# Seeding the recurrent sums in PSUM from the scalar engine, with a half of the input share in each of the two partial sums

A Trainium2 kernel in raw Bass, reviewed for correctness before it was run.

## The reference

~~~python
import numpy as np
import jax
import jax.numpy as jnp
def _softmax(x, axis=-1):
    return jax.nn.softmax(x, axis=axis)
def _gelu(x):
    return jax.nn.gelu(x, approximate=True)
def _silu(x):
    return jax.nn.silu(x)
def _sigmoid(x):
    return jax.nn.sigmoid(x)
def _layernorm(x, axis=-1, eps=1e-05):
    m = jnp.mean(x, axis=axis, keepdims=True)
    v = jnp.var(x, axis=axis, keepdims=True)
    return (x - m) / jnp.sqrt(v + eps)
def _scatter_add(tgt, idx, src, axis=0):
    return tgt.at[idx].add(src)
def _segment_sum(src, seg, n):
    return jax.ops.segment_sum(src, seg, n)
kernel_name = 'mk_cond_resid_d4_seqx_r2_c4d35f'
def setup_inputs(seed: int=0):
    np.random.seed(seed)
    _w = jnp.asarray
    def _rec_inputs():
        import jax
        import jax.numpy as jnp
        _rk = jax.random.key(seed)
        x = -0.000125 + 0.9999 * jax.random.normal(jax.random.fold_in(_rk, 1), (16, 512, 512), jnp.float32)
        _lenS = 512 - jax.random.randint(jax.random.fold_in(_rk, 7), (16,), 0, max(1, 512 // 4) + 1, jnp.int32)
        _lenS2 = 512 - jax.random.randint(jax.random.fold_in(_rk, 8), (16,), 0, max(1, 512 // 4) + 1, jnp.int32)
        cond_1024 = 0.00782532 + 1.00527 * jax.random.normal(jax.random.fold_in(_rk, 11), (16, 512), jnp.float32)
        return (x, cond_1024)
    x, cond_1024 = _rec_inputs()
    def _L0_cond_setup():
        import jax, jax.numpy as jnp
        import numpy as np
        INV_SQRT2 = 0.7071067811865476
        key = jax.random.key(seed)
        k1, k2, k3, k4 = jax.random.split(key, 4)
        B, N, d = (8, 2048, 512)
        scale = 1.0 / np.sqrt(d)
        return {'v': jax.random.normal(k1, (B, N, d), dtype=jnp.float32), 'q_pool': jax.random.normal(k2, (B, d), dtype=jnp.float32), 'W1': jax.random.normal(k3, (d, d), dtype=jnp.float32) * scale, 'b1': jnp.zeros((d,), dtype=jnp.float32), 'W2': jax.random.normal(k4, (d, d), dtype=jnp.float32) * scale, 'b2': jnp.zeros((d,), dtype=jnp.float32)}
    _L0_cond_all = _L0_cond_setup()
    _L0_cond_in = {k: v for k, v in _L0_cond_all.items() if k in ('W1', 'b1', 'W2', 'b2')}
    del _L0_cond_all
    def _L1_cond_setup():
        import jax, jax.numpy as jnp
        import numpy as np
        import math
        N, T, D, H = (128, 256, 512, 512)
        key = jax.random.key(seed)
        k1, k2, k3, k4 = jax.random.split(key, 4)
        x = jax.random.normal(k1, (N, T, D), dtype=jnp.float32)
        h0 = jax.random.normal(k2, (N, H), dtype=jnp.float32)
        Wx = jax.random.normal(k3, (D, H), dtype=jnp.float32) / math.sqrt(D)
        Wh = jax.random.normal(k4, (H, H), dtype=jnp.float32) / math.sqrt(H)
        b = jnp.zeros((H,), dtype=jnp.float32)
        return {'x': x, 'h0': h0, 'Wx': Wx, 'Wh': Wh, 'b': b}
    _L1_cond_all = _L1_cond_setup()
    _L1_cond_in = {k: v for k, v in _L1_cond_all.items() if k in ('Wx', 'Wh', 'b')}
    del _L1_cond_all
    def _L2_cond_setup():
        import jax, jax.numpy as jnp
        import numpy as np
        EPS = 1e-08
        key = jax.random.key(seed)
        ks = jax.random.split(key, 8)
        B, S, D, H = (8, 1024, 512, 512)
        scale = 1.0 / np.sqrt(D)
        return {'input_seq': jax.random.normal(ks[0], (B, S, D), dtype=jnp.float32), 'initial_hidden': jax.random.normal(ks[1], (B, H), dtype=jnp.float32), 'W_f': jax.random.normal(ks[2], (H, D), dtype=jnp.float32) * scale, 'b_f': jnp.zeros((H,), dtype=jnp.float32), 'W_i': jax.random.normal(ks[3], (H, D), dtype=jnp.float32) * scale, 'b_i': jnp.zeros((H,), dtype=jnp.float32), 'W_h': jax.random.normal(ks[4], (H, D), dtype=jnp.float32) * scale, 'b_h': jnp.zeros((H,), dtype=jnp.float32)}
    _L2_cond_all = _L2_cond_setup()
    _L2_cond_in = {k: v for k, v in _L2_cond_all.items() if k in ('W_f', 'b_f', 'W_i', 'b_i', 'W_h', 'b_h')}
    del _L2_cond_all
    def _L3_cond_setup():
        import jax, jax.numpy as jnp
        import numpy as np
        B, T, D = (128, 32, 512)
        ADA, INTER, RANK = (512, 512, 8)
        LN_EPS = 1e-05
        def _layernorm(x, g, b):
            mu = jnp.mean(x, axis=-1, keepdims=True)
            var = jnp.var(x, axis=-1, keepdims=True)
            return (x - mu) * jax.lax.rsqrt(var + LN_EPS) * g + b
        key = jax.random.key(seed)
        ks = jax.random.split(key, 9)
        return {'x': jax.random.normal(ks[0], (B, T, D), dtype=jnp.float32), 'ada_emb': jax.random.normal(ks[1], (B, ADA), dtype=jnp.float32), 'base_layer': jax.random.normal(ks[2], (D, D), dtype=jnp.float32), 'w1': jax.random.normal(ks[3], (ADA, INTER), dtype=jnp.float32) * 0.02, 'b1': jnp.zeros((INTER,), dtype=jnp.float32), 'w2': jax.random.normal(ks[4], (INTER, 2 * D * RANK), dtype=jnp.float32) * 0.02, 'b2': jnp.zeros((2 * D * RANK,), dtype=jnp.float32), 'ln_g': jnp.ones((ADA,), dtype=jnp.float32), 'ln_b': jnp.zeros((ADA,), dtype=jnp.float32)}
    _L3_cond_all = _L3_cond_setup()
    _L3_cond_in = {k: v for k, v in _L3_cond_all.items() if k in ('base_layer', 'w1', 'b1', 'w2', 'b2', 'ln_g', 'ln_b')}
    del _L3_cond_all
    return {'x': x, 'cond_1024': cond_1024, 'L0_cond_W1': _L0_cond_in['W1'], 'L0_cond_b1': _L0_cond_in['b1'], 'L0_cond_W2': _L0_cond_in['W2'], 'L0_cond_b2': _L0_cond_in['b2'], 'L1_cond_Wx': _L1_cond_in['Wx'], 'L1_cond_Wh': _L1_cond_in['Wh'], 'L1_cond_b': _L1_cond_in['b'], 'L2_cond_W_f': _L2_cond_in['W_f'], 'L2_cond_b_f': _L2_cond_in['b_f'], 'L2_cond_W_i': _L2_cond_in['W_i'], 'L2_cond_b_i': _L2_cond_in['b_i'], 'L2_cond_W_h': _L2_cond_in['W_h'], 'L2_cond_b_h': _L2_cond_in['b_h'], 'L3_cond_base_layer': _L3_cond_in['base_layer'], 'L3_cond_w1': _L3_cond_in['w1'], 'L3_cond_b1': _L3_cond_in['b1'], 'L3_cond_w2': _L3_cond_in['w2'], 'L3_cond_b2': _L3_cond_in['b2'], 'L3_cond_ln_g': _L3_cond_in['ln_g'], 'L3_cond_ln_b': _L3_cond_in['ln_b']}
def reference(x, cond_1024, L0_cond_W1, L0_cond_b1, L0_cond_W2, L0_cond_b2, L1_cond_Wx, L1_cond_Wh, L1_cond_b, L2_cond_W_f, L2_cond_b_f, L2_cond_W_i, L2_cond_b_i, L2_cond_W_h, L2_cond_b_h, L3_cond_base_layer, L3_cond_w1, L3_cond_b1, L3_cond_w2, L3_cond_b2, L3_cond_ln_g, L3_cond_ln_b):
    import jax
    import jax.numpy as jnp
    def _L0_cond_ref(v, q_pool, W1, b1, W2, b2):
        import jax, jax.numpy as jnp
        import numpy as np
        INV_SQRT2 = 0.7071067811865476
        B, N, d = v.shape
        h = jax.nn.silu(q_pool @ W1.T + b1)
        gate = jax.nn.sigmoid(h @ W2.T + b2)[:, None, :]
        levels = int(np.log2(N))
        a = v
        details = []
        for _ in range(levels):
            e, o = (a[:, 0::2], a[:, 1::2])
            details.append((e - o) * INV_SQRT2)
            a = (e + o) * INV_SQRT2
        a = a * gate
        for dc in reversed(details):
            dc = dc * gate
            e = (a + dc) * INV_SQRT2
            o = (a - dc) * INV_SQRT2
            n = e.shape[1]
            a = jnp.stack([e, o], axis=2).reshape(B, 2 * n, d)
        return v + a
    def _L1_cond_ref(x, h0, Wx, Wh, b):
        import jax, jax.numpy as jnp
        import numpy as np
        import math
        N, T, D, H = (128, 256, 512, 512)
        xw = jnp.einsum('ntd,dh->nth', x, Wx) + b
        def step(h_prev, xw_t):
            h_next = jnp.tanh(xw_t + h_prev @ Wh)
            return (h_next, h_next)
        _, hs = jax.lax.scan(step, h0, jnp.swapaxes(xw, 0, 1))
        return jnp.swapaxes(hs, 0, 1)
    def _L2_cond_ref(input_seq, initial_hidden, W_f, b_f, W_i, b_i, W_h, b_h):
        import jax, jax.numpy as jnp
        import numpy as np
        EPS = 1e-08
        forget_gate = jax.nn.sigmoid(jnp.einsum('bsd,hd->bsh', input_seq, W_f) + b_f)
        input_gate = jax.nn.sigmoid(jnp.einsum('bsd,hd->bsh', input_seq, W_i) + b_i)
        gate_sum = forget_gate + input_gate + EPS
        forget_norm = forget_gate / gate_sum
        input_norm = input_gate / gate_sum
        candidate = jnp.einsum('bsd,hd->bsh', input_seq, W_h) + b_h
        new_info = input_norm * candidate
        log_ret = jnp.log(forget_norm + EPS)
        log_cumprod = jnp.cumsum(log_ret, axis=1)
        B, _, H = log_cumprod.shape
        padded = jnp.concatenate([jnp.zeros((B, 1, H), dtype=log_cumprod.dtype), log_cumprod], axis=1)
        scaling = jnp.exp(log_cumprod[:, -1:, :] - padded[:, :-1, :])
        hidden = jnp.cumsum(scaling * new_info, axis=1)
        hidden = hidden + jnp.exp(log_cumprod) * initial_hidden[:, None, :]
        return hidden
    def _L3_cond_ref(x, ada_emb, base_layer, w1, b1, w2, b2, ln_g, ln_b):
        import jax, jax.numpy as jnp
        import numpy as np
        B, T, D = (128, 32, 512)
        ADA, INTER, RANK = (512, 512, 8)
        LN_EPS = 1e-05
        def _layernorm(x, g, b):
            mu = jnp.mean(x, axis=-1, keepdims=True)
            var = jnp.var(x, axis=-1, keepdims=True)
            return (x - mu) * jax.lax.rsqrt(var + LN_EPS) * g + b
        b, t, d = x.shape
        ae = _layernorm(ada_emb, ln_g, ln_b)
        h = jax.nn.gelu(ae @ w1 + b1, approximate=False)
        xw = h @ w2 + b2
        x_a, x_b = jnp.split(xw, 2, axis=-1)
        x_a = x_a.reshape(b, d, RANK)
        x_b = x_b.reshape(b, d, RANK)
        layer = base_layer[None, :, :] + jnp.einsum('bdr,bkr->bdk', x_a, x_b)
        out = jnp.einsum('btc,bco->bto', x, layer)
        return x + out
    x = x + _L0_cond_ref(x, cond_1024, L0_cond_W1, L0_cond_b1, L0_cond_W2, L0_cond_b2)
    x = x + _L1_cond_ref(x, cond_1024, L1_cond_Wx, L1_cond_Wh, L1_cond_b)
    x = x + _L2_cond_ref(x, cond_1024, L2_cond_W_f, L2_cond_b_f, L2_cond_W_i, L2_cond_b_i, L2_cond_W_h, L2_cond_b_h)
    x = x + _L3_cond_ref(x, cond_1024, L3_cond_base_layer, L3_cond_w1, L3_cond_b1, L3_cond_w2, L3_cond_b2, L3_cond_ln_g, L3_cond_ln_b)
    return x
_drawn_inputs = setup_inputs
def setup_inputs(seed=0):
    import zlib
    import numpy as np
    out = dict(_drawn_inputs(seed))
    spreads = {'L0_cond_b1': (0.0, 0.8),
     'L0_cond_b2': (0.0, 0.8),
     'L1_cond_b': (0.0, 0.487),
     'L2_cond_b_f': (0.0, 0.8),
     'L2_cond_b_i': (0.0, 0.8),
     'L2_cond_b_h': (0.0, 0.8),
     'L3_cond_b1': (0.0, 0.507),
     'L3_cond_b2': (0.0, 0.1),
     'L3_cond_ln_g': (1.0, 0.6),
     'L3_cond_ln_b': (0.0, 0.8)}
    factors = {'L2_cond_W_f': 6.925, 'L2_cond_W_i': 7.051, 'L2_cond_W_h': 4.689}
    for name, (base, spread) in spreads.items():
        noise = np.random.default_rng([zlib.crc32(name.encode()), seed]).standard_normal(out[name].shape)
        drawn = base * np.exp(spread * noise) if base else spread * noise
        out[name] = jnp.asarray(drawn.astype(out[name].dtype))
    for name, factor in factors.items():
        out[name] = (out[name] * factor).astype(out[name].dtype)
    return out
~~~

## The kernel before

This version passed the check below.

Parts that the change does not touch are left out, as marked.

~~~python
import itertools
from contextlib import ExitStack
import concourse.bass as bass
from concourse import mybir
P = 128
B, T, D = 16, 512, 512
C = D // P
TS = 32
NBLK = T // TS
TOK = B * TS
RANK = 8
PADB = 32
PAIR = 2 * RANK
EPS2 = 1e-8
XT = 5
KINDS = "xfic"
TOP, LOW = 2.0 ** 113, 2.0 ** -14
WMIN, XMIN = 2.0 ** -100, 2.0 ** -7
LN_EPS = 1e-5
PIECES = 8
PW = TOK // PIECES
OCT = 8
RING = 2
SEG = TS + 1
HALF = B // 2
NT = T // P
F32, F32R, F16, BF16, I32 = mybir.dt.float32, mybir.dt.float32r, mybir.dt.float16, mybir.dt.bfloat16, mybir.dt.int32
ALU, ACT, AX = mybir.AluOpType, mybir.ActivationFunctionType, mybir.AxisListType
QUOTA = 6
GM = 3 * C
CARRIED = 10
GROUPS = [("x", 0), ("x", 1), ("x", 2), ("x", 3), ("f", 0), ("i", 0), ("f", 1), ("i", 1), ("c", 0), ("f", 2), ("i", 2), ("c", 1),
          ("f", 3), ("i", 3), ("c", 2), ("c", 3)]
LAST_GROUPS = [(k, m) for m in range(C) for k in "fi"] + [("c", m) for m in range(C)]
ACT_WORK = {1: [("x2h", 0), ("x2h", 1)], 2: [("x2h", 2), ("x2h", 3)], 3: [("x", 0), ("g", 3)], 4: [("x", 1)], 6: [("x", 2)], 8: [("x", 3)],
            10: [("f", 0)], 12: [("i", 0)], 13: [("x1h", 0)], 14: [("f", 1)], 16: [("i", 1)], 17: [("x1h", 1)], 19: [("g", 0)], 20: [("f", 2)],
            21: [("x1h", 2)], 22: [("i", 2)], 23: [("g", 1)], 25: [("x1h", 3)], 26: [("f", 3)], 28: [("i", 3)], 29: [("g", 2)]}
DVE_EARLY = {0: [("r", 3, 6)], 2: [("k", 1, 0)], 4: [("k", 1, 1)], 5: [("k", 2, 0)], 6: [("k", 2, 1)], 7: [("k", 3, 0)], 8: [("k", 3, 1)],
             11: [("zr", 0)], 14: [("r", 0, 0)], 15: [("r", 0, 3)], 16: [("r", 0, 6)], 18: [("r", 1, 0)], 19: [("r", 1, 3)], 20: [("r", 1, 6)],
             22: [("k", 0, 0)], 24: [("r", 2, 0)], 25: [("r", 2, 2)], 26: [("r", 2, 5)], 28: [("k", 0, 1)], 30: [("r", 3, 0)], 31: [("r", 3, 3)]}
DVE_LATE = {0: [("r", 3, 7), ("a", 1)], 1: [("n", 2)], 2: [("p", 1, 0)], 3: [("n", 3)], 4: [("p", 1, 1)], 5: [("p", 2, 0)], 6: [("p", 2, 1)],
# ... lines 42 to 46 left out
AHEAD = 4
JOINED = 5
# ... lines 49 to 61 left out
ACT_LAST = moved_up(ACT_WORK, "fig")
DVE_EARLY_LAST, DVE_LATE_LAST = (moved_up(t, ("x1", "s", "r", "n", "p", "k")) for t in (DVE_EARLY, DVE_LATE))
UNITS = {3 + (9 * u + 4) // 5: u for u in range(4 * C)}
X_FIRST = 6
X_COUNT = [0 if t < X_FIRST or t in UNITS else 5 if t in (6, 10, 15, 19) else 4 for t in range(30)]
X_CUTS = list(itertools.accumulate(X_COUNT, initial=0))
X_DONE = [next(t for t in range(len(X_COUNT)) if X_CUTS[t + 1] >= GM * (m + 1)) for m in range(C)]
ACT_FIRST = {2: [("x1h1", 0)], 3: [("x1h1", 1)], 4: [("x1h1", 2)], 5: [("x1h1", 3)], 12: [("x", 0)],
# ... lines 70 to 72 left out
ACT_SECOND = {0: [("w", 9), ("u", 10)], 1: [("up0", 0), ("x2h", 0)], 2: [("up0", 1), ("x2h", 1)], 3: [("x", 0), ("up0", 2)], 4: [("x", 1), ("x2h", 2)],
# ... lines 74 to 76 left out
BOUND_FIRST, BOUND_C, BOUND_STEP = 15, 30, 11
DVE_FIRST_EARLY = {BOUND_FIRST: [("zr", 0)], BOUND_C: [("zr", 1)]}
DVE_FIRST_LATE = {1: [("x11", 0), ("aw", 0, 0)], 2: [("hgT",), ("x11", 1)], 3: [("x11", 2), ("aw", 0, 1)], 4: [("x11", 3), ("aw", 0, 2)],
# ... lines 80 to 86 left out
SLOTS = B * C
SUMS = C * 2 * B
def build(nc, a, out):
    with ExitStack() as ctx:
        def sb(name, shape, dt=F32):
            return ctx.enter_context(nc.sbuf_tensor(name, shape, dt))
        def ps(name, shape):
            return ctx.enter_context(nc.psum_tensor(name, shape, F32))
        def sem(name):
            return ctx.enter_context(nc.semaphore(name))
        x2_d, g_d, n_d = (nc.dram_tensor(s, [B, P, C, T], F32, kind="Internal").ap() for s in ("x2_d", "g_d", "n_d"))
        xa_d = nc.dram_tensor("xa_d", [RANK, B, D], F32, kind="Internal").ap()
        xb_d = nc.dram_tensor("xb_d", [B, RANK, D], F32, kind="Internal").ap()
        xs_d = nc.dram_tensor("xs_d", [B, 2, RANK, D], F32, kind="Internal").ap()
# ... lines 101 to 106 left out
        with ExitStack() as early:
            x3h0, x3l0, x3h1, x3l1 = (early.enter_context(nc.sbuf_tensor(s, [P, C, TOK], F32R)) for s in ("x3h0", "x3l0", "x3h1", "x3l1"))
# ... lines 109 to 111 left out
        with ExitStack() as early:
            late1, late2 = (early.enter_context(nc.sbuf_tensor(f"late{e}", [P, C, D], F32)) for e in (1, 2))
        x1hi, x1lo = sb("x1hi", [P, C, TOK], F32R), sb("x1lo", [P, C, TOK], F32R)
        x1h, x1l = sb("x1h", [P, C, TOK], F16), sb("x1l", [P, C, TOK], F16)
        with ExitStack() as early:
            stage1, stage2 = (early.enter_context(nc.sbuf_tensor(f"stage{e}", [P, C, D], F32)) for e in (1, 2))
# ... lines 118 to 121 left out
        with ExitStack() as early:
            c2s = early.enter_context(nc.sbuf_tensor("c2s", [P, C, D], F32))
        gst = sb("gst", [P, C, B, SEG])
        nst = sb("nst", [P, 2, TOK])
        with ExitStack() as early:
            rawi = early.enter_context(nc.sbuf_tensor("rawi", [P, C, D], F32))
        with ExitStack() as early:
            row = early.enter_context(nc.sbuf_tensor("row", [1, 3, D], F32))
            cent = early.enter_context(nc.sbuf_tensor("cent", [B, D], F32))
# ... lines 131 to 138 left out
        warm = sb("warm", [P, 1])
        three, amax = sb("three", [P, P], BF16), sb("amax", [P, 9, 5], BF16)
        total, inv, sup = sb("total", [P, 7]), sb("inv", [P, C + NBLK]), sb("sup", [P, C + NBLK])
        ratio, gscale, cbias, cwide, itok = (sb("ratio", [P, NBLK]), sb("gscale", [P, NBLK, C]), sb("cbias", [P, NBLK, C]), sb("cwide", [P, C]),
                                             sb("itok", [P, NT]))
        xa = sb("xa", [P, C, B, PAIR])
        xar = sb("xar", [P, D])
        aeT, hT, hgT = (sb(s, [P, C, PADB]) for s in ("aeT", "hT", "hgT"))
        stat, ones = sb("stat", [B, 4]), sb("ones", [1, P])
        ae, scale = sb("ae", [B, D]), sb("scale", [B, B])
        sg, hg, zs = (sb(s, [P, P]) for s in ("sg", "hg", "zs"))
        recb, aux, spare, konst = ps("recb", [P, TOK]), ps("aux", [P, TOK]), ps("spare", [P, TOK]), ps("konst", [P, TOK])
        bank = [ps(f"bank{i}", [P, TOK]) for i in range(4)]
        sums = [recb[:, e * SUMS:(e + 1) * SUMS].rearrange("p (c a b) -> p c a b", c=C, a=2) for e in range(2)]
        turned = recb[:, 2 * P:3 * P]
        halves = recb[:, 2 * P:2 * P + 2]
        by_batch = turned.rearrange("p (c b) -> p c b", c=C)[:, :, 0:B]
        peak, spread = recb[0:1, 3 * P:4 * P], recb[:, C * 2 * B:C * 2 * B + 4]
        z, z3 = aux[:, 0:P], spare[:, 0:P]
        cols = spare[:, P:P + C * B].rearrange("p (c b) -> p c b", c=C)
        xat = aux[:].rearrange("p (c r b) -> p c r b", c=C, r=RANK)
        lrp = [aux, spare]
        hps, gate2, gate2s = (konst[:, e * C * B:(e + 1) * C * B].rearrange("p (c b) -> p c b", c=C) for e in range(3))
        bounds = recb[:, 3 * P:4 * P]
        fps = aux[:]
        pz = spare[:, 0:HALF * SEG]
        w1T, w2T, w1h, wx, wh = stage1[:], chunked(xw[1]), xt[2][:], xt[4][:], gates[:, 0:C]
        raw = {"x": wx, "f": xt[3][:], "i": rawi[:], "c": xt[4][:]}
        ring = [flat(stage2[:]), flat(stage1[:]), flat(gates[:, 0:C])]
        lr = [rbuf[:, e, :].rearrange("p (r d) -> p r d", r=RANK) for e in range(2)]
        crow = xar[0:B, :]
# ... lines 170 to 181 left out
        xbs = [xbt[:, q, :] for q in range(2)]
        yp = [recb[:, 0:P], turned]
        obank = bank + [spare]
        def quarter(b, t):
            return obank[(NT * b + t) % len(obank)]
        (d_cond, d_w1, d_w2, d_wh, d_rows, d_crow, d_h1, d_bias, d_c2, d_f, d_i, d_c) = (
            sem("p_" + s) for s in "d_cond d_w1 d_w2 d_wh d_rows d_crow d_h1 d_bias d_c2 d_f d_i d_c".split())
        d_wx = [sem(f"p_d_wx{k}") for k in range(C)]
        d_raw = {"f": d_f, "i": d_i, "c": d_c}
        s_am, s_bd, s_ws, s_up, s_hx, s_tok = (sem("v_" + s) for s in "s_am s_bd s_ws s_up s_hx s_tok".split())
        d_ring, d_lr = [sem(f"p_d_ring{e}") for e in range(3)], [sem(f"p_d_lr{e}") for e in range(2)]
        (s_id, s_one, s_cols, s_colsT, s_z, s_zc, s_v, s_sg, s_turn, s_turned, s_ln, s_ae, s_mx, s_amx, s_wh, s_bc, s_wxh, s_wxl, s_w3h, s_w3l,
         s_hyp, s_lr) = (
            sem("p_" + s) for s in ("s_id s_one s_cols s_colsT s_z s_zc s_v s_sg s_turn s_turned s_ln s_ae s_mx s_amx s_wh s_bc s_wxh s_wxl s_w3h s_w3l "
                                    "s_hyp s_lr").split())
        (s_x1, s_x1h, s_x1l, s_xp, s_xw, s_rec, s_halves, s_pre, s_h, s_hb, s_hs, s_x2, s_x2h, s_x2l, s_lowd, s_f, s_i, s_c, s_fs, s_is, s_gs, s_r, s_fr,
         s_in, s_g, s_n, s_zero, s_car, s_P, s_X) = (
            sem("r_" + s) for s in ("s_x1 s_x1h s_x1l s_xp s_xw s_rec s_halves s_pre s_h s_hb s_hs s_x2 s_x2h s_x2l s_lowd s_f s_i s_c s_fs s_is s_gs s_r s_fr "
                                    "s_in s_g s_n s_zero s_car s_P s_X").split())
        d_x, d_g, d_X = ([sem(f"r_d_{s}{m}") for m in range(C)] for s in ("x", "g", "X"))
        d_n = [sem(f"r_d_n{e}") for e in range(2)]
        d_xar, d_xb, d_xs, d_base, s_xat, s_xah, s_xal, s_xbh, s_xbl, s_b2, s_bh, s_bl = (
            sem("b_" + s) for s in "d_xar d_xb d_xs d_base s_xat s_xah s_xal s_xbh s_xbl s_b2 s_bh s_bl".split())
        d_e = {k: [sem(f"t_d_e{k}{q}") for q in range(2)] for k in "gnx"}
        d_t = {k: [[sem(f"t_d_{k}{q}{h}") for h in range(2)] for q in range(2)] for k in "gnx"}
        d_xbs, d_out = [sem(f"t_d_xbs{q}") for q in range(2)], [sem(f"t_d_out{t}") for t in range(NT)]
        (s_cb, s_gc, s_nc, s_xc, s_one2, s_S, s_u, s_H, s_x3, s_x3h, s_x3l, s_pm, s_yp, s_yh, s_yf, s_yl, s_op, s_o, s_ol) = (
            sem("t_" + s) for s in "s_cb s_gc s_nc s_xc s_one2 s_S s_u s_H s_x3 s_x3h s_x3l s_pm s_yp s_yh s_yf s_yl s_op s_o s_ol".split())
        made = {"x": s_xp, "f": s_f, "i": s_i, "c": s_c}
        def emptied(kind):
            return {"x": s_xw, "f": s_fs, "i": s_is, "c": s_n}[kind]
        def known(q):
            return 8 * max(2, q)
# ... lines 215 to 228 left out
        def _(sp):
# ... lines 230 to 324 left out
            for j in range(1, NBLK):
                if j == NBLK - 1:
                    sp.wait_ge(s_xp, C * NBLK)
                    sp.dma_start(braw, a["base"]).then_inc(d_base, 16)
                    for e in range(2):
# ... lines 330 to 334 left out
                if j == NBLK - 1:
# ... lines 336 to 339 left out
                    for e in range(2):
                        sp.wait_ge(d_n[e], 32 * (NBLK - 2))
                    sp.wait_ge(s_rec, TS * (NBLK - 1))
                    sp.wait_ge(s_pre, TS * (NBLK - 1))
                    for k, dst, src in (("g", gin, g_d), ("n", nin, n_d), ("x", xin, x2_d)):
                        sp.dma_start(dst[0][:, :, 0:early], src[0, :, :, 0:early]).then_inc(d_e[k][0], 16)
# ... lines 346 to 390 left out
            def load_factor(b):
# ... lines 392 to 394 left out
                else:
                    sp.wait_ge(s_c, C * NBLK)
                for t in range(NT):
                    sp.dma_start(xbs[q][t * PADB:t * PADB + PAIR].bitcast(F32), xs_d[b].rearrange("n r d -> (n r) d")).then_inc(d_xbs[q], 16)
# ... lines 399 to 425 left out
                    load("x", b + 2, 0)
                    load("x", b + 2, 1)
            store(B - 1, 0)
            for e, t in enumerate((1, 3)):
                sp.wait_ge(s_ol, e + 1)
                sp.dma_start(out[B - 1, t * P:(t + 1) * P, :], oout[:, t, :]).then_inc(d_out[t], 16)
            for t in range(NT):
                sp.wait_ge(d_out[t], 16 * B)
        @block.tensor
        def _(pe):
            def bound(at, n, entries, seen):
                pe.wait_ge(s_am, seen)
                nc.tensor.matmul(bounds[:, at:at + 5 * n], three[:], entries.rearrange("p n e -> p (n e)"), start=False, stop=True, skip_group_check=True)
            def step(j, t):
                pe.wait_ge(s_hs, TS * j + t + 1)
                if j == 0 and t == BOUND_FIRST:
                    bound(0, 7, amax[:, 0:7, :], 6 * C)
                elif j == 0 and t == BOUND_C:
                    bound(35, 1, amax[:, 3:4, :], 7 * C)
                elif 0 < j and j + 2 < NBLK and t == BOUND_STEP:
                    bound(30 + 5 * j + 5, 1, amax[:, 7 + j % 2:8 + j % 2, :], C * (j + 7))
                for k in range(C):
                    for m in range(C):
                        for w in (wh_hi, wh_lo):
                            last = nc.tensor.matmul(sums[t % 2][:, m].rearrange("p a b -> p (a b)"), w[:, k, m * P:(m + 1) * P],
                                                    hs[:, k].rearrange("p a b -> p (a b)"), start=False, stop=(k == C - 1), skip_group_check=True)
                last.then_inc(s_rec, 1)
            def bank_free(j, n):
                if n >= C and (GROUPS[n - C][0] != "x" or j + 1 < NBLK):
                    kind, m = GROUPS[n - C]
                    pe.wait_ge(emptied(kind), C * (j + 1 if kind == "x" else j - 1) + m + 1)
                elif j <= 1:
                    pe.wait_ge(s_xw, C * j + n + 1 if j else C)
                else:
                    kind, m = GROUPS[3 * C + n % C]
                    pe.wait_ge(emptied(kind), C * (j - 2) + m + 1)
            def group_part(n, lo, hi, j):
                kind, m = GROUPS[n]
                b = j + 1 if kind == "x" else j - 1
                if lo == 0:
                    bank_free(j, n)
                    if kind == "x":
                        pe.wait_ge(s_x1h, C * (b + 1))
                        pe.wait_ge(s_x1l, C * (b + 1))
                    if b == (2 if kind == "x" else 0):
                        pe.wait_ge(s_w3l, C * (KINDS.index(kind) + 1))
                whi, wlo = whole if kind == "x" and b < 2 else half[kind]
                ahi, alo = ((x1hi, x1lo) if b < 2 else (x1h, x1l)) if kind == "x" else (x2h, x2l)
                for e in range(lo, hi):
# ... lines 475 to 478 left out
                    if n == C and term == 0:
                        pe.wait_ge(s_x2h, C * b + k + 1)
                    elif n == C and term == 2:
                        pe.wait_ge(s_x2l, C * b + k + 1)
                    last = nc.tensor.matmul(bank[n % C][:], w[:, k, m * P:(m + 1) * P], act[:, k, :], start=(e == 0), stop=(e == GM - 1))
                if hi == GM:
# ... lines 485 to 533 left out
            for e, k in ((0, 0), (0, 1), (1, 0), (1, 1), (0, 2), (0, 3), (1, 2), (1, 3)):
                pe.wait_ge(s_x1h, k + 1)
                pe.wait_ge((s_wxh, s_wxl)[e], k + 1)
                for m in range(C):
# ... lines 538 to 553 left out
            dense(aeT, w1h, 2, z3)
            pe.wait_ge(s_x1l, C)
            for m in range(C):
                for k in range(C):
                    last = nc.tensor.matmul(bank[m][:], whole[0][:, k, m * P:(m + 1) * P], x1lo[:, k, :], start=False, stop=(k == C - 1))
                last.then_inc(s_xp, 1)
                if m == 1:
                    pe.wait_ge(s_zc, 1)
                    turn(zs, turned)
            pe.wait_ge(s_turned, 3)
            nc.tensor.matmul(recb[:, 0:2 * SUMS], whole[0][:, 0, 0:P], x1hi[:, 0, 0:2 * SUMS], start=True, stop=True).then_inc(s_rec, 1)
            pe.wait_ge(s_sg, 3)
            pe.wait_ge(s_wh, 9)
# ... lines 567 to 578 left out
            for j in range(1, NBLK):
                for t in range(TS):
# ... lines 581 to 591 left out
                    if j == NBLK - 1 and t == 2:
                        pe.wait_ge(d_xar, 16)
                        pe.wait_ge(s_gs, C * (j - 1))
                        for c in range(C):
                            last = nc.tensor.transpose(xat[:, c].rearrange("p r b -> p (r b)"), xar[:, c * P:(c + 1) * P], ident[:])
# ... lines 597 to 601 left out
            def last_high(n):
                kind, m = LAST_GROUPS[n]
                for k in range(C):
                    if n == 0:
                        pe.wait_ge(s_x2h, C * b + k + 1)
                    for e, w in enumerate(half[kind]):
                        nc.tensor.matmul(bank[n % C][:], w[:, k, m * P:(m + 1) * P], x2h[:, k, :], start=(k == 0 and e == 0), stop=False)
            def last_low(n):
                kind, m = LAST_GROUPS[n]
                for k in range(C):
                    if n == 0:
                        pe.wait_ge(s_lowd, k + 1)
                    last = nc.tensor.matmul(bank[n % C][:], half[kind][0][:, k, m * P:(m + 1) * P], x2l[:, k, :], start=False, stop=(k == C - 1))
                last.then_inc(made[kind], 1)
# ... lines 616 to 661 left out
                chunk_products(b, C - 1)
                pe.wait_ge(s_yl, b + 1)
                pe.wait_ge(d_xbs[b % 2], 16 * NT * (b // 2 + 1))
                for y, rows in ((ysh, PAIR), (ysl, RANK)):
                    for t in range(NT):
                        part = slice(t * PADB, t * PADB + rows)
                        last = nc.tensor.matmul(quarter(b, t)[:], y[b % 2][part], xbs[b % 2][part], start=False, stop=(y is ysl), tile_position=(t * PADB, 0))
                        if y is ysl:
                            last.then_inc(s_op, 1)
                if JOINED <= b < B - 1:
                    for m in range(C):
                        factor_products(b + 1, m)
        @block.scalar
        def _(act):
            unscale = act.alloc_register("unscale")
            def tanh(j, t):
                o = (TS * j + t) // OCT
                act.wait_ge(s_pre, TS * j + t + 1)
                nc.scalar.activation(hs[:, :, 0, :], pre[t % 2][:], ACT.Tanh, scale=unscale).then_inc(s_h, 1)
                nc.scalar.activation(hps, pre[t % 2][:], ACT.Tanh, scale=unscale).then_inc(s_h, 1)
                if t % OCT == 0 and o >= RING:
                    act.wait_ge(s_x2, o - RING + 1)
                nc.scalar.activation(hbuf[:, t % (RING * OCT)], pre[t % 2][:], ACT.Tanh, scale=unscale).then_inc(s_hb, 1)
            def x1_high(q, m):
                act.wait_ge(s_x1, C * q + m + 1)
                if q and q != 2:
                    act.wait_ge(s_xp, C * q)
                nc.scalar.copy((x1hi if q < 2 else x1h)[:, m, :], xt[q % XT][:, m, :]).then_inc(s_x1h, 1)
            def input_products(q, m):
                act.wait_ge(s_xp, C * q + m + 1)
                if q >= 2 and m == 0:
                    act.wait_ge(s_bd, known(q) if q > 2 else 8)
                nc.scalar.activation(xw[q % 2][:, :, m, :].rearrange("p t b -> p b t"), bank[m][:].rearrange("p (b t) -> p b t", t=TS),
                                     ACT.Identity, bias=sbx[:, m:m + 1], scale=whs[:, 2:3] if q < 2 else gscale[:, q, 0:1]).then_inc(s_xw, 1)
            def x2_high(b, m):
                act.wait_ge(s_x2, C * (b + 1))
                if b:
                    act.wait_ge(s_c, C * b)
                else:
                    act.wait_ge(s_hyp, C * C)
                    act.wait_ge(s_up, C + m + 1)
                nc.scalar.copy(x2h[:, m, :], xt[b % XT][:, m, :]).then_inc(s_x2h, 1)
            def gate(b, kind, m, n):
                act.wait_ge(made[kind], C * b + m + 1)
                if kind == "f" and m == 0:
                    act.wait_ge(s_bd, known(b) if b > 2 else 8)
                scale = gscale[:, b, KINDS.index(kind):KINDS.index(kind) + 1]
                if C * b + m >= 2 and not (kind == "i" and b == NBLK - 1 and m >= 2):
                    act.wait_ge(s_g if kind == "f" else s_n, C * b + m - 1)
                if kind == "i":
                    nc.scalar.activation(ivalue(b, m), bank[n % C][:], ACT.Sigmoid, bias=bias["i"][:, m:m + 1], scale=scale).then_inc(s_is, 1)
                else:
                    nc.scalar.activation(fbuf[:, m % 2, :], bank[n % C][:], ACT.Sigmoid, bias=bias["f"][:, m:m + 1], scale=scale)
                    act.wait_ge(s_gs, C * b + m) if C * b + m else act.wait_ge(s_lr, C)
                    if b == NBLK - 2 and m == 0:
                        act.wait_ge(s_xal, 1)
                    nc.scalar.activation(fps, bank[n % C][:], ACT.Sigmoid, bias=bias["f"][:, m:m + 1], scale=scale).then_inc(s_fs, 1)
            def forget_share(b, m):
                act.wait_ge(s_fr, C * b + m + 1)
                if b:
                    act.wait_ge(d_g[m], 16 * b)
                    act.wait_ge(s_P, 2 * (C * (b - 1) + m + 1))
                else:
                    act.wait_ge(s_zero, 2)
                nc.scalar.activation(gst[:, m, :, 1:SEG], fbuf[:, m % 2, :].rearrange("p (b t) -> p b t", t=TS), ACT.Copy, bias=EPS2).then_inc(s_g, 1)
            def weight_up(n):
                k, m = n // C, n % C
# ... lines 729 to 731 left out
                piece = raw[KINDS[k]][:, m, :]
                nc.scalar.activation(piece, piece, ACT.Copy, scale=sup[:, k:k + 1]).then_inc(s_ws, 1)
            def block_up(q, m):
                if q:
                    act.wait_ge(s_x1l, 2 * C)
                else:
                    act.wait_ge(s_x2, C)
                nc.scalar.activation(xt[q][:, m, :], xt[q][:, m, :], ACT.Copy, scale=sup[:, C + q:C + q + 1]).then_inc(s_up, 1)
            def weight_high(n):
                act.wait_ge(s_ws, n + 1)
# ... lines 742 to 847 left out
            def info_sum(m):
                act.wait_ge(s_c, C * last + m + 1)
                act.wait_ge(d_n[m % 2], 16 * (2 * last + m // 2))
                if m >= 2:
# ... lines 852 to 854 left out
            def x3_high(k):
# ... lines 856 to 859 left out
                else:
                    act.wait_ge((s_f, s_i)[b], C * NBLK)
                nc.scalar.copy(x3hi[b % 2][:, m, :], xin[b % 2][:, m, :]).then_inc(s_x3h, 1)
            def y_high(b):
# ... lines 864 to 866 left out
                else:
                    act.wait_ge(s_c, C * NBLK)
                nc.scalar.copy(ysh[b % 2], yp[b % 2]).then_inc(s_yh, 1)
                if b >= 2:
                    act.wait_ge(s_yl, b - 1)
                nc.scalar.copy(yf[b % 2], yp[b % 2]).then_inc(s_yf, 1)
            def put_out(b, t):
# ... lines 874 to 876 left out
                elif t == 0:
                    act.wait_ge(s_tok, C)
                nc.scalar.activation(oout[:, t, :], quarter(b, t)[:], ACT.Copy, scale=itok[:, t:t + 1]).then_inc(s_o, 1)
            last = NBLK - 1
            for m in range(C):
# ... lines 882 to 926 left out
        def _(pool):
            def x1_low(q, m):
                pool.wait_ge(s_x1h, C * q + m + 1)
                if q < 2:
                    nc.gpsimd.tensor_tensor(x1lo[:, m, :], xt[q % XT][:, m, :], x1hi[:, m, :].bitcast(F32), ALU.subtract).then_inc(s_x1l, 1)
                else:
                    nc.gpsimd.tensor_tensor(x1l[:, m, :], xt[q % XT][:, m, :], x1h[:, m, :], ALU.subtract).then_inc(s_x1l, 1)
            def x2_low(b, m):
                pool.wait_ge(s_x2h, C * b + m + 1)
                nc.gpsimd.tensor_tensor(x2l[:, m, :], xt[b % XT][:, m, :], x2h[:, m, :], ALU.subtract).then_inc(s_x2l, 1)
            def add_h(j, s, lo=0, hi=OCT):
# ... lines 938 to 950 left out
                if hi == OCT:
                    last.then_inc(s_x2, 1)
            def shares(b, m):
                pool.wait_ge(s_r, PIECES * (C * b + m + 1))
                nc.gpsimd.tensor_tensor(ivalue(b, m), ivalue(b, m), rbuf[:, m % 2, :], ALU.mult).then_inc(s_in, 1)
                nc.gpsimd.tensor_tensor(fbuf[:, m % 2, :], fbuf[:, m % 2, :], rbuf[:, m % 2, :], ALU.mult).then_inc(s_fr, 1)
            def add_P(b, m):
                pool.wait_ge(s_P, 2 * (C * b + m + 1))
                pool.wait_ge(*((s_x2l, C * (b + 1)) if b + 1 < NBLK else (s_lowd, C)))
                xs = xt[b % XT][:, m, :].rearrange("p (b t) -> p b t", t=TS)
                nc.gpsimd.tensor_tensor(xs, xs, pout[:, m, :, 1:SEG], ALU.add).then_inc(s_X, 1)
# ... lines 962 to 1043 left out
            def x3_low(k):
                b, m = k // C, k % C
                pool.wait_ge(s_x3h, k + 1)
                if k == C:
                    pool.wait_ge(s_c, C * NBLK)
                nc.gpsimd.tensor_tensor(x3lo[b % 2][:, m, :], xin[b % 2][:, m, :], x3hi[b % 2][:, m, :].bitcast(F32), ALU.subtract).then_inc(s_x3l, 1)
            def y_low(b):
# ... lines 1051 to 1097 left out
        def _(dve):
            def x1_gated(q, m):
# ... lines 1100 to 1103 left out
                gate = gate2 if q < 2 else gate2s
                nc.vector.tensor_tensor(xs, xs, gate[:, m, :].unsqueeze(2).to_broadcast([P, B, TS]), ALU.mult).then_inc(s_x1, 1)
            def greatest(src, to):
                nc.vector.tensor_reduce(to, src, axis=AX.X, op=ALU.max, apply_absolute_value=True).then_inc(s_am, 1)
            def greatest_x(q, m):
                if q < 2:
                    dve.wait_ge(s_x1, C * q + m + 1)
                else:
                    dve.wait_ge(d_x[m], 16 * (q + 1))
# ... lines 1113 to 1131 left out
            def outer(to, by_kind, by_block):
                shape = [P, 3, C]
                nc.vector.tensor_tensor(to, by_kind.unsqueeze(1).to_broadcast(shape), by_block.unsqueeze(2).to_broadcast(shape), ALU.mult).then_inc(s_bd, 1)
            def first_scales():
                nc.vector.tensor_scalar(inv[:, 0:1], inv[:, 0:1], whs[:, 2:3], None, ALU.mult).then_inc(s_bd, 1)
# ... lines 1137 to 1149 left out
            def gate_sum(b, m):
                dve.wait_ge(s_fs, C * b + m + 1)
                dve.wait_ge(s_is, C * b + m + 1)
                if C * b + m >= 2:
                    dve.wait_ge(s_in, C * b + m - 1)
                    dve.wait_ge(s_fr, C * b + m - 1)
                nc.vector.scalar_tensor_tensor(rbuf[:, m % 2, :], fps, EPS2, ivalue(b, m), ALU.add, ALU.add).then_inc(s_gs, 1)
            def recip(b, m, e, n=1):
                if e == 0:
                    dve.wait_ge(s_gs, C * b + m + 1)
                piece = rbuf[:, m % 2, e * PW:(e + n) * PW]
                nc.vector.reciprocal(piece, piece).then_inc(s_r, n)
            def new_info(b, m, n):
                dve.wait_ge(s_c, C * b + m + 1)
                dve.wait_ge(s_in, C * b + m + 1)
                if 2 * b + m // 2:
# ... lines 1166 to 1173 left out
                part = slice(h * HALF, (h + 1) * HALF)
                if C * b + m + h:
                    dve.wait_ge(s_P, 2 * (C * b + m) + h)
                src = pout[:, m, part, TS] if b else condT[:, m, part]
                if m == 0 and h == 0:
                    dve.wait_ge(s_bd, known(b))
                nc.vector.tensor_scalar(pz.rearrange("p (b t) -> p b t", t=SEG)[:, :, 0], src, ratio[:, b:b + 1], None, ALU.mult).then_inc(s_car, 1)
            def decay(b, m, h):
                part = slice(h * HALF, (h + 1) * HALF)
                dve.wait_ge(s_g, C * b + m + 1)
                dve.wait_ge(s_car, 2 * (C * b + m) + h + 1)
                if b and h == 0:
                    dve.wait_ge(s_X, C * (b - 1) + m + 1)
                dst, src = (s[:, m, part, :].rearrange("p b t -> p (b t)") for s in (pout, gst))
                nc.vector.tensor_tensor_scan(dst, src, pz, 0.0, ALU.mult, ALU.add).then_inc(s_P, 1)
            def seed(j, t):
                j, t = j + t // TS, t % TS
                if j == NBLK:
                    return
                if t == 0 and j:
                    dve.wait_ge(s_xw, C * (j + 1))
                gate = xw[j % 2][:, t].unsqueeze(2).to_broadcast([P, C, 2, B])
                keep = halves.unsqueeze(1).unsqueeze(3).to_broadcast([P, C, 2, B])
                nc.vector.tensor_tensor(sums[t % 2], gate, keep, ALU.mult)
            def work(j, t, item):
                kind, m = item[0], item[1]
                b = (TS * j + t - CARRIED) // TS - 1
                if kind == "x1":
                    if j + 2 < NBLK:
                        x1_gated(j + 2, m)
                    elif j + 1 == NBLK:
                        if m == 0:
                            dve.wait_ge(d_base, 16)
                        at = slice(m * P, (m + 1) * P)
                        nc.vector.scalar_tensor_tensor(braw[:, m, at], ident[:], 2.0, braw[:, m, at], ALU.mult, ALU.add).then_inc(s_b2, 1)
                elif kind in ("a", "b"):
                    q = j + (2 if kind == "a" else 3)
                    if q < NBLK and (q, m) not in ((3, 1), (4, 0)):
                        greatest_x(q, m)
# ... lines 1213 to 1240 left out
            def first_work(item):
# ... lines 1242 to 1260 left out
                else:
                    dve.wait_ge(s_turn, 4)
                    nc.vector.tensor_copy(hgT[:].rearrange("p c b -> p (c b)"), z).then_inc(s_turned, 1)
            nc.vector.memset(hs[:], 0.0).then_inc(s_hs, 1)
            nc.vector.memset(aeT[:], 0.0)
            nc.vector.memset(three[:], 3.0)
# ... lines 1267 to 1273 left out
            dve.wait_ge(s_ln, 1)
            nc.vector.scalar_tensor_tensor(cent[:], stat[:, 0:1].to_broadcast([B, D]), -1.0 / D, crow, ALU.mult, ALU.add).then_inc(s_ln, 1)
            dve.wait_ge(s_turn, 1)
            nc.vector.tensor_copy(hT[:].rearrange("p c b -> p (c b)"), turned).then_inc(s_turned, 1)
# ... lines 1278 to 1288 left out
            dve.wait_ge(s_ln, 6)
            nc.vector.tensor_scalar(scale[:], ident[0:B, 0:B], stat[:, 0:1], None, ALU.mult).then_inc(s_ae, 1)
            dve.wait_ge(d_wh, 16)
            nc.vector.tensor_reduce(whs[:, 0:1], wh, axis=AX.XY, op=ALU.max, apply_absolute_value=True).then_inc(s_mx, 1)
# ... lines 1293 to 1316 left out
            nc.vector.tensor_copy(zs[:], z).then_inc(s_zc, 1)
            dve.wait_ge(s_wh, 8)
            nc.vector.scalar_tensor_tensor(wh_lo, wh, whs[:, 2:3], wh_hi, ALU.mult, ALU.subtract).then_inc(s_wh, 1)
            dve.wait_ge(s_turn, 3)
            nc.vector.tensor_scalar(h0wh[:], by_batch, whs[:, 2:3], None, ALU.mult).then_inc(s_turned, 1)
            for m in range(C // 2, C):
                dve.wait_ge(s_xp, m + 1)
                nc.vector.tensor_scalar(xw[0][:, :, m, :].rearrange("p t b -> p b t"), bank[m][:].rearrange("p (b t) -> p b t", t=TS),
                                        whs[:, 2:3], sbx[:, m:m + 1], ALU.mult, ALU.add).then_inc(s_xw, 1)
            dve.wait_ge(s_xw, C)
            dve.wait_ge(s_turned, 3)
            for j in range(NBLK):
                for t in range(TS):
                    if j == 0 and t == 0:
                        nc.vector.tensor_tensor(pre[0][:], xw[0][:, 0], h0wh[:], ALU.add).then_inc(s_pre, 1)
                        dve.wait_ge(s_rec, 1)
                        nc.vector.memset(halves[:, 0:1], 1.0)
                        nc.vector.memset(halves[:, 1:2], 0.0).then_inc(s_halves, 1)
                        dve.wait_ge(s_halves, 1)
                    else:
                        dve.wait_ge(s_rec, TS * j + t + 1)
                        nc.vector.tensor_reduce(pre[t % 2][:], sums[t % 2].rearrange("p c a b -> p c b a"), axis=AX.X, op=ALU.add).then_inc(s_pre, 1)
                    seed(j, t + 1)
                    if j == 0:
                        for item in DVE_FIRST_EARLY.get(t, []):
                            first_work(item)
                    elif j + 1 == NBLK:
                        for at, item in DVE_EARLY_LAST.get(t, []):
                            work(j, at, item)
                    else:
                        for item in DVE_EARLY.get(t, []):
                            work(j, t, item)
                    dve.wait_ge(s_h, 2 * (TS * j + t) + 2)
                    nc.vector.tensor_tensor(hs[:, :, 1, :], hps, hs[:, :, 0, :], ALU.subtract).then_inc(s_hs, 1)
                    if j == 0:
                        for item in DVE_FIRST_LATE.get(t, []):
                            first_work(item)
                    elif j + 1 == NBLK:
# ... lines 1355 to 1375 left out
            def suffix(k):
# ... lines 1377 to 1380 left out
                elif k == 0:
                    dve.wait_ge(s_one2, 2)
                    dve.wait_ge(s_rec, TS * NBLK)
                nc.vector.tensor_tensor_scan(scan[k % 4][:, ::-1], gin[b % 2][:, m, ::-1], konst[:, 1:2].to_broadcast([P, T]), inv[:, C - 1:C],
                                             ALU.mult, ALU.mult).then_inc(s_S, 1)
# ... lines 1386 to 1404 left out
            last = NBLK - 1
            dve.wait_ge(s_hs, TS * NBLK + 1)
            nc.vector.memset(konst[:], 1.0).then_inc(s_one2, 1)
            for m in range(C):
                dve.wait_ge(s_x2h, C * last + m + 1)
                nc.vector.tensor_tensor(x2l[:, m, :], xlast[:, m, :], x2h[:, m, :], ALU.subtract).then_inc(s_lowd, 1)
            dve.wait_ge(s_one2, 1)
            nc.vector.tensor_copy(konst[:].rearrange("p (b t) -> p b t", t=TS)[:, 1:, 0], ratio[:, 1:]).then_inc(s_one2, 1)
# ... lines 1413 to 1456 left out
def kernel(**inputs):
# ... lines 1458 to 1482 left out
    for name, view in laid.items():
        v = _np.ascontiguousarray(view)
        arrays[f"in_{name}"] = v
        args[name] = nc.dram_tensor(f"in_{name}", v.shape, _mybir.dt.from_np(v.dtype), kind="ExternalInput").ap()
    out = nc.dram_tensor("out_0", (B, T, D), F32, kind="ExternalOutput").ap()
# ... lines 1488 to 1491 left out
~~~

## The change

The recurrent step preloads a PSUM region with the input product, so that the matmuls of `step` accumulate on top of it. This version moves the preload from the vector engine to the scalar engine. The scalar engine writes half of the gate into each of the two partial sums right after the two tanh results that the step's critical path needs. That takes one operation off the vector engine's chain, removes the `halves` constant, and hands the preload to the tensor engine through a new counter, `s_seed`.

~~~diff
--- before.py
+++ after.py
@@ -150,9 +150,8 @@
         recb, aux, spare, konst = ps("recb", [P, TOK]), ps("aux", [P, TOK]), ps("spare", [P, TOK]), ps("konst", [P, TOK])
         bank = [ps(f"bank{i}", [P, TOK]) for i in range(4)]
         sums = [recb[:, e * SUMS:(e + 1) * SUMS].rearrange("p (c a b) -> p c a b", c=C, a=2) for e in range(2)]
         turned = recb[:, 2 * P:3 * P]
-        halves = recb[:, 2 * P:2 * P + 2]
         by_batch = turned.rearrange("p (c b) -> p c b", c=C)[:, :, 0:B]
         peak, spread = recb[0:1, 3 * P:4 * P], recb[:, C * 2 * B:C * 2 * B + 4]
         z, z3 = aux[:, 0:P], spare[:, 0:P]
         cols = spare[:, P:P + C * B].rearrange("p (c b) -> p c b", c=C)
@@ -193,11 +192,11 @@
         (s_id, s_one, s_cols, s_colsT, s_z, s_zc, s_v, s_sg, s_turn, s_turned, s_ln, s_ae, s_mx, s_amx, s_wh, s_bc, s_wxh, s_wxl, s_w3h, s_w3l,
          s_hyp, s_lr) = (
             sem("p_" + s) for s in ("s_id s_one s_cols s_colsT s_z s_zc s_v s_sg s_turn s_turned s_ln s_ae s_mx s_amx s_wh s_bc s_wxh s_wxl s_w3h s_w3l "
                                     "s_hyp s_lr").split())
-        (s_x1, s_x1h, s_x1l, s_xp, s_xw, s_rec, s_halves, s_pre, s_h, s_hb, s_hs, s_x2, s_x2h, s_x2l, s_lowd, s_f, s_i, s_c, s_fs, s_is, s_gs, s_r, s_fr,
+        (s_x1, s_x1h, s_x1l, s_xp, s_xw, s_rec, s_seed, s_pre, s_h, s_hb, s_hs, s_x2, s_x2h, s_x2l, s_lowd, s_f, s_i, s_c, s_fs, s_is, s_gs, s_r, s_fr,
          s_in, s_g, s_n, s_zero, s_car, s_P, s_X) = (
-            sem("r_" + s) for s in ("s_x1 s_x1h s_x1l s_xp s_xw s_rec s_halves s_pre s_h s_hb s_hs s_x2 s_x2h s_x2l s_lowd s_f s_i s_c s_fs s_is s_gs s_r s_fr "
+            sem("r_" + s) for s in ("s_x1 s_x1h s_x1l s_xp s_xw s_rec s_seed s_pre s_h s_hb s_hs s_x2 s_x2h s_x2l s_lowd s_f s_i s_c s_fs s_is s_gs s_r s_fr "
                                     "s_in s_g s_n s_zero s_car s_P s_X").split())
         d_x, d_g, d_X = ([sem(f"r_d_{s}{m}") for m in range(C)] for s in ("x", "g", "X"))
         d_n = [sem(f"r_d_n{e}") for e in range(2)]
         d_xar, d_xb, d_xs, d_base, s_xat, s_xah, s_xal, s_xbh, s_xbl, s_b2, s_bh, s_bl = (
@@ -437,8 +436,9 @@
                 pe.wait_ge(s_am, seen)
                 nc.tensor.matmul(bounds[:, at:at + 5 * n], three[:], entries.rearrange("p n e -> p (n e)"), start=False, stop=True, skip_group_check=True)
             def step(j, t):
                 pe.wait_ge(s_hs, TS * j + t + 1)
+                pe.wait_ge(s_seed, TS * j + t)
                 if j == 0 and t == BOUND_FIRST:
                     bound(0, 7, amax[:, 0:7, :], 6 * C)
                 elif j == 0 and t == BOUND_C:
                     bound(35, 1, amax[:, 3:4, :], 7 * C)
@@ -673,13 +673,23 @@
                         factor_products(b + 1, m)
         @block.scalar
         def _(act):
             unscale = act.alloc_register("unscale")
+            def seed(n):
+                if n == T:
+                    return
+                if n == 1:
+                    act.wait_ge(s_rec, 1)
+                if n % TS == 0:
+                    act.wait_ge(s_xw, C * (n // TS + 1))
+                gate = xw[n // TS % 2][:, n % TS].unsqueeze(2).to_broadcast([P, C, 2, B])
+                nc.scalar.activation(sums[n % 2], gate, ACT.Copy, scale=0.5).then_inc(s_seed, 1)
             def tanh(j, t):
                 o = (TS * j + t) // OCT
                 act.wait_ge(s_pre, TS * j + t + 1)
                 nc.scalar.activation(hs[:, :, 0, :], pre[t % 2][:], ACT.Tanh, scale=unscale).then_inc(s_h, 1)
                 nc.scalar.activation(hps, pre[t % 2][:], ACT.Tanh, scale=unscale).then_inc(s_h, 1)
+                seed(TS * j + t + 1)
                 if t % OCT == 0 and o >= RING:
                     act.wait_ge(s_x2, o - RING + 1)
                 nc.scalar.activation(hbuf[:, t % (RING * OCT)], pre[t % 2][:], ACT.Tanh, scale=unscale).then_inc(s_hb, 1)
             def x1_high(q, m):
@@ -689,8 +699,9 @@
                 nc.scalar.copy((x1hi if q < 2 else x1h)[:, m, :], xt[q % XT][:, m, :]).then_inc(s_x1h, 1)
             def input_products(q, m):
                 act.wait_ge(s_xp, C * q + m + 1)
                 if q >= 2 and m == 0:
+                    act.wait_ge(s_seed, TS * (q - 1) - 1)
                     act.wait_ge(s_bd, known(q) if q > 2 else 8)
                 nc.scalar.activation(xw[q % 2][:, :, m, :].rearrange("p t b -> p b t"), bank[m][:].rearrange("p (b t) -> p b t", t=TS),
                                      ACT.Identity, bias=sbx[:, m:m + 1], scale=whs[:, 2:3] if q < 2 else gscale[:, q, 0:1]).then_inc(s_xw, 1)
             def x2_high(b, m):
@@ -1185,17 +1196,8 @@
                 if b and h == 0:
                     dve.wait_ge(s_X, C * (b - 1) + m + 1)
                 dst, src = (s[:, m, part, :].rearrange("p b t -> p (b t)") for s in (pout, gst))
                 nc.vector.tensor_tensor_scan(dst, src, pz, 0.0, ALU.mult, ALU.add).then_inc(s_P, 1)
-            def seed(j, t):
-                j, t = j + t // TS, t % TS
-                if j == NBLK:
-                    return
-                if t == 0 and j:
-                    dve.wait_ge(s_xw, C * (j + 1))
-                gate = xw[j % 2][:, t].unsqueeze(2).to_broadcast([P, C, 2, B])
-                keep = halves.unsqueeze(1).unsqueeze(3).to_broadcast([P, C, 2, B])
-                nc.vector.tensor_tensor(sums[t % 2], gate, keep, ALU.mult)
             def work(j, t, item):
                 kind, m = item[0], item[1]
                 b = (TS * j + t - CARRIED) // TS - 1
                 if kind == "x1":
@@ -1328,16 +1330,11 @@
             for j in range(NBLK):
                 for t in range(TS):
                     if j == 0 and t == 0:
                         nc.vector.tensor_tensor(pre[0][:], xw[0][:, 0], h0wh[:], ALU.add).then_inc(s_pre, 1)
-                        dve.wait_ge(s_rec, 1)
-                        nc.vector.memset(halves[:, 0:1], 1.0)
-                        nc.vector.memset(halves[:, 1:2], 0.0).then_inc(s_halves, 1)
-                        dve.wait_ge(s_halves, 1)
                     else:
                         dve.wait_ge(s_rec, TS * j + t + 1)
                         nc.vector.tensor_reduce(pre[t % 2][:], sums[t % 2].rearrange("p c a b -> p c b a"), axis=AX.X, op=ALU.add).then_inc(s_pre, 1)
-                    seed(j, t + 1)
                     if j == 0:
                         for item in DVE_FIRST_EARLY.get(t, []):
                             first_work(item)
                     elif j + 1 == NBLK:
~~~

## The check

The check is the build for the chip, then a run in the instruction-level simulator with its race detector on. The run must end, and the outputs must be finite and agree with the reference within bounds. The ways it can end:

A. it passes
B. a data race: two accesses to the same memory (SBUF, PSUM or DRAM) that nothing orders, a PSUM bank conflict among them
C. a semaphore race: a wait that different increments can meet, or an increment or clear that is not ordered with a wait and can change what the wait sees
D. deadlock or hang: instructions wait on each other for ever, whether the build finds the cycle, the simulator stops, or the run times out
E. NaN or inf turns up in an output or on the way
F. wrong values: finite, but they differ from the reference by more than the check allows
G. a read of memory that was never written or still holds another tile's data, or an access out of bounds
H. the build refuses the kernel: no space, an operand or instruction that the hardware rules do not allow, or a check of the builder such as low-precision accumulation
I. the chip stops the program with an error

## The review, before the run

**Counts of `s_seed`.** `seed(n)` runs for n = 1..511, once per `tanh(j, t)`, and leaves the counter at n. `step` waits with `pe.wait_ge(s_seed, TS * j + t)`, so step n needs exactly seed n. Only the scalar engine increments it. Safe.

**Bytes of `sums`.** `seed(n)` overwrites `sums[n % 2]`, last read by the reduce of step n-2. The scalar engine has already waited for `s_pre` ≥ n, which the reduce of step n-1 posts. The matmuls of step n-1 finished before that reduce. The reduce of step n follows `s_rec`, hence the tensor engine's wait for `s_seed`. For n = 1, `s_pre` does not cover the opening matmul, and `act.wait_ge(s_rec, 1)` does. Safe.

**`xw` reuse.** `input_products(q, 0)` overwrites `xw[q % 2]`, read by seeds up to n = 32(q-1)-1. The wait `s_seed >= TS * (q - 1) - 1` is exact. It comes in block q-1, after those seeds were issued, so it cannot block itself.

**Self-wait at block ends.** `seed(32(j+1))` waits for `s_xw` ≥ 4(j+2) on the engine that posts it. In ordinary blocks the "x" items sit at t = 3, 4, 6, 8. In block 0 the last x product is made at t = 28 by `X_CUTS`. Its scalar item is in a left-out line, probably t = 30, still ahead of `tanh(0, 31)`. Small residual risk of a hang.

**Numerics and written bits.** 0.5·gate twice sums to gate, and halving is exact. Scalar writes leave the bits alone, and the opening `start=True` matmul set them on columns 0..255, so later matmuls accumulate as before. The broadcast operand has three free dimensions and an fp32 output. Safe.

**Bank `recb`, the least trusted place.** This one bank holds `sums` (columns 0..255) and also `bounds = recb[:, 3 * P:4 * P]`. The Trainium skill's PSUM page says that two engines may not access one bank and quadrant at once, even at disjoint columns, so ordering is needed per bank.

The tensor engine writes `bounds` inside `step`, at t = `BOUND_FIRST` (15) and `BOUND_C` (30) in block 0 and at `BOUND_STEP` (11) later. The vector engine's "zr" items are at those very steps: `DVE_FIRST_EARLY = {BOUND_FIRST: [("zr", 0)], BOUND_C: [("zr", 1)]}` and `11: [("zr", 0)]` in `DVE_EARLY`. Their body is left out, but the slots fit a read of `bounds` covered by the step's `s_rec` wait.

The early slot used to be safe. It lies after the reduce and before the `s_hs` increment, so the tensor engine could not touch the bank, and the seed was on the vector engine itself.

Now trace block 0, t = 15:
- The vector engine's reduce posts `s_pre` = 16, and then it runs "zr" on `recb`.
- The scalar engine, released by `s_pre` ≥ 16, writes `hs` and `hps`, then `seed(16)` writes `sums[0]` in `recb`.
- The vector engine's next wait is `s_h` ≥ 32, which only orders the two tanhs before the subtraction.

Nothing makes `seed(16)` wait for "zr", and nothing makes "zr" wait for the seed. `s_hs`, which follows "zr", is awaited by the tensor engine but not by `seed`. The pair recurs at t = 30 and at t = 11 of later blocks. In time "zr" probably ends during the two tanhs, so the values would likely be right. A detector that goes by ordering should still report it.

The late items look safe. `x1_gated` reads `gate2s` in `konst` while `hps` shares that bank, but late items precede the next `s_pre`. The old split into early and late thus fits per-bank ordering, and the change breaks the early half.

The forecast rests on "zr" reading `bounds`, and on bank conflicts being judged by ordering rather than by overlap in time.

A 24%, B 64%, C 2%, D 4%, E 1%, F 2%, G 1%, H 2%, I 0%

Forecast: B

## The result

The version failed with a data race.

~~~text
PsumBankConflict: PSUM bank conflict (core 0): Activation WRITE(recb) and the earlier DVE READ(recb) both use PSUM bank 0, partitions 0-31, and nothing orders them: the earlier instruction is DVE instruction #97 and engine Activation is only synchronized with DVE instructions through #96. Two engines may not access one 2048-byte PSUM bank within the same 32-partition quadrant at the same time, reads included and whether or not their bytes overlap (here partitions 0-127 on DVE and 0-127 on Activation): the bank is one single-ported RAM per partition and the hardware does not arbitrate. On trn2 the NEFF runs to completion and NRT reports TRAINIUM_NC_ERROR_TYPE_PSUM_COLLISION (NRT_EXEC_COMPLETED_WITH_ERR, code 1004), a colliding read can return corrupted data and a colliding Activation or DVE write is mostly dropped; measured for every pairing of a PE write, an Activation read or write and a DVE read or write in one block, clean across quadrants and across banks. Order the two with a semaphore wait, or put them on different banks. (neuron-cc's scheduler fences such pairs, in a pass concourse does not run; Tile serializes the accesses to each PSUM bank.)
Prior Instruction I-29995 : DVE TensorReduce out=[dt.float32@total_set:[[7, 128], [1, 7]]] in=[dt.float32@recb_set+384:[[512, 128], [5, 7], [1, 5]]] op=AluOpType.add axis=AxisListType.X  update:S[v_s_bd]++1
Current Instruction I-23994 : ACT Activation out=[dt.float32@recb_set:[[512, 128], [1, 128]]] in=[dt.float32@xw0_set+1024:[[2048, 128], [16, 4], [0, 2], [1, 16]], 0, 0.5, 0] func=ActivationFunctionType.Copy  update:S[r_s_seed]++1
~~~

## The repair

A later version passed the same check. Against the failing version:

~~~diff
--- before.py
+++ after.py
@@ -675,18 +675,24 @@
         def _(act):
             unscale = act.alloc_register("unscale")
             def seed(n):
                 if n == T:
                     return
                 if n == 1:
                     act.wait_ge(s_rec, 1)
                 if n % TS == 0:
                     act.wait_ge(s_xw, C * (n // TS + 1))
+                if n - 1 == BOUND_FIRST:
+                    act.wait_ge(s_bd, 1)
+                elif n - 1 == BOUND_C:
+                    act.wait_ge(s_bd, 9)
+                elif TS < n < T - 2 * TS and (n - 1) % TS == BOUND_STEP:
+                    act.wait_ge(s_bd, 8 * (n // TS + 1) + 1)
                 gate = xw[n // TS % 2][:, n % TS].unsqueeze(2).to_broadcast([P, C, 2, B])
                 nc.scalar.activation(sums[n % 2], gate, ACT.Copy, scale=0.5).then_inc(s_seed, 1)
             def tanh(j, t):
                 o = (TS * j + t) // OCT
                 act.wait_ge(s_pre, TS * j + t + 1)
                 nc.scalar.activation(hs[:, :, 0, :], pre[t % 2][:], ACT.Tanh, scale=unscale).then_inc(s_h, 1)
                 nc.scalar.activation(hps, pre[t % 2][:], ACT.Tanh, scale=unscale).then_inc(s_h, 1)
                 seed(TS * j + t + 1)
                 if t % OCT == 0 and o >= RING:
~~~

## Why

The fault is in PSUM bank `recb`, which two engines now use in the same interval with no order between them.

**Who shares the bank.**
- `sums` takes columns 0 to 255 (`SUMS` is 4·2·16 = 128, twice).
- `bounds = recb[:, 3 * P:4 * P]` takes columns 384 to 511.
- The bytes are disjoint. The Trainium skill's page on PSUM says that two engines may not touch one bank and 32-partition quadrant at once, so columns do not separate them.

**Which trip.**
- The tool's write reads `xw0_set+1024`. One step of `xw` holds C·B = 64 values, so 1024 is step 16, and `recb_set` at offset 0 is `sums[0]`. This is `seed(16)`, called from `tanh(0, 15)`.
- The tool's read starts at `recb_set+384`, which is `bounds`, and covers 7 groups of 5. That matches `bound(0, 7, ...)` at `BOUND_FIRST` = 15. On the vector engine it is the item `BOUND_FIRST: [("zr", 0)]`, and its update is on `s_bd`.

**Order of events at j = 0, t = 15.**
- The vector engine's `tensor_reduce` into `pre` posts `s_pre` = 16, and then "zr" reads `bounds`.
- The scalar engine needs only `act.wait_ge(s_pre, TS * j + t + 1)`, that is 16. It then runs two tanhs and `seed(16)`.
- No wait between them covers "zr". The message says this as DVE #97 with the scalar engine synchronized only through #96. That fits #96 being the `tensor_reduce` that posts `s_pre`, although the body of "zr" is left out.
- The vector engine's `dve.wait_ge(s_h, ...)` comes after "zr" and constrains only the vector engine.

Before the change both accesses were vector-engine instructions, so no two engines met. The next tensor-engine access waits for `s_hs`, which the vector engine posts after "zr".

**The repair.** It adds three waits ahead of the write, one for each kind of place where "zr" runs early:
- `act.wait_ge(s_bd, 1)` for n = 16. The offending read prints an update of `s_bd`; that it is the first one is inferred from this wait and the passing run, since the body of "zr" is left out.
- `act.wait_ge(s_bd, 9)` for n = 31. `known` counts 8 increments per round, so 9 is the first of the second round.
- `act.wait_ge(s_bd, 8 * (n // TS + 1) + 1)` for n = 32j + 12. In block 1 this is 17. The bound `TS < n < T - 2 * TS`, that is 32 < n < 448, admits j = 1 to 13, which matches `0 < j and j + 2 < NBLK` in `step`.

These waits are a cure and do not merely silence the check. The read must complete before the write may start. The printed lines show no cycle through the step: "zr" comes before the vector engine's wait on `s_h`, and the two tanhs that post `s_h` come before the wait in `seed`. The repair consists of these lines alone.

`s_seed`, the wait in `step`, the wait in `input_products` and the factor 0.5 have nothing to do with the fault. They are unchanged in the version that passed.

**Not settled.** The failing run stopped at the first pair. That n = 31 and the later blocks would also have been reported is inferred from the printed slots and the repair's waits, and was not run. Neither was a repair with only the first wait. That waiting for the first increment of each round suffices rests on the passing run, since the rest of "zr" is left out.

## On a chip

It can do harm if the two accesses overlap in time: the skill's PSUM page and the tool message say the run ends with a collision error (code 1004) and a colliding read may return wrong data. Here that would damage the totals read from `bounds`. Two tanhs run before the seed, so the overlap may seldom or never occur in practice; no chip run is shown.

## The review in hindsight

The review was right in letter and place. The deciding step was to judge `recb` by bank rather than by bytes, and then to trace t = 15: "Nothing makes `seed(16)` wait for "zr", and nothing makes "zr" wait for the seed." The tool names that pair, with `xw0_set+1024` counting out to step 16 and `recb_set+384` to `bounds`.

The assumption it stated, that the left-out "zr" body reads `bounds`, is confirmed by the printed read. Its other assumption, that the detector goes by ordering rather than by overlap in time, is confirmed by "nothing orders them". The repair puts waits at the three places the review listed: t = 15, t = 30 and t = 11 of later blocks.

The points it closed as safe (the counts of `s_seed`, reuse of `xw`, the halves, the written bits), and the wait at block ends, where it left a small risk of a hang, are consistent with the repaired version, which passed with them unchanged.

## What to carry to other kernels

When an operation moves from one engine to another, list every other access to its PSUM bank, whatever the columns, because order that came free from one engine's queue is lost. A wait on an earlier result of an engine does not cover what that engine does next: look for instructions between the posted semaphore and the next one that the other engine waits for. For items that run only at certain steps, check that some wait orders them at those steps, and work out the count for each.
